# A change to a kernel

A Trainium2 kernel in raw Bass. Each change is traced through the code before it is run; then its result is given, and at the end why.

## The inputs

The reference program's inputs, by name, type and shape:

~~~text
x: float32 [64, 128, 256]
ctx_1024: float32 [64, 128, 256]
L0_attn_in_proj_w: float32 [1288, 256]
L0_attn_conv_w: float32 [768, 1, 4]
L0_attn_conv_b: float32 [768]
L0_attn_norm_w: float32 [512]
L0_attn_out_proj_w: float32 [256, 512]
L0_attn_dt_bias: float32 [8]
L0_attn_A_log: float32 [8]
L0_attn_D_param: float32 [8]
L0_xattn_Wq: float32 [256, 256]
L0_xattn_bq: float32 [256]
L0_xattn_Wk: float32 [256, 256]
L0_xattn_bk: float32 [256]
L0_xattn_Wv: float32 [256, 256]
L0_xattn_bv: float32 [256]
L0_xattn_Wo: float32 [256, 256]
L0_xattn_bo: float32 [256]
L0_ffn_wf: float32 [256, 256]
L0_ffn_uf: float32 [256, 256]
L0_ffn_bf: float32 [256]
L0_ffn_wi: float32 [256, 256]
L0_ffn_ui: float32 [256, 256]
L0_ffn_bi: float32 [256]
L0_ffn_wc: float32 [256, 256]
L0_ffn_uc: float32 [256, 256]
L0_ffn_bc: float32 [256]
L0_ffn_wo: float32 [256, 256]
L0_ffn_uo: float32 [256, 256]
L0_ffn_bo: float32 [256]
L0_ffn_in_c: float32 [256]
L1_attn_w_q: float32 [256, 256]
L1_attn_w_k: float32 [256, 64]
L1_attn_w_v: float32 [256, 64]
L1_attn_w_o: float32 [256, 256]
L1_attn_g: float32 [256]
L1_xattn_Wq: float32 [256, 256]
L1_xattn_bq: float32 [256]
L1_xattn_Wk: float32 [256, 256]
L1_xattn_bk: float32 [256]
L1_xattn_Wv: float32 [256, 256]
L1_xattn_bv: float32 [256]
L1_ffn_gate_w: float32 [8, 256]
L1_ffn_lb_bias: float32 [8]
L1_ffn_expert_gate_w: float32 [8, 128, 256]
L1_ffn_expert_up_w: float32 [8, 128, 256]
L1_ffn_expert_down_w: float32 [8, 256, 128]
L1_ffn_shared_gate_w: float32 [256, 256]
L1_ffn_shared_up_w: float32 [256, 256]
L1_ffn_shared_down_w: float32 [256, 256]
~~~

## The kernel

This version passes the check below. Parts that the changes do not touch are left out, as marked.

~~~python
from contextlib import ExitStack, contextmanager
import numpy as np
import concourse.bass as bass
from concourse import mybir
P = 128
D = 256
DI = 512
NH = 8
HD = 64
CONV = 4
XBC = DI + 2 * P
HEADS = 16
# ... lines 13 to 46 left out
SIGNALS = {
# ... lines 48 to 54 left out
    "layer0": """
# ... lines 56 to 58 left out
        m_cur m_xn m_tr m_xnT m_xbc m_raw m_tap m_conv2 m_conv m_z m_ztanh m_zg m_xtanh m_xbcs
        m_xtr m_g m_xt m_xdt m_xd m_gm m_cum m_rel m_exp m_M m_y m_yx m_y2 m_ss m_seed m_rs
# ... lines 61 to 87 left out
def decoder(nc, args, xo_dram, cum_dram, table, out):
# ... lines 89 to 95 left out
    with ExitStack() as stack:
        def sb(name, shape, dt=F32):
            return stack.enter_context(nc.sbuf_tensor(name, shape, dt))
        S = {name: stack.enter_context(nc.semaphore(name))
             for name in ["const_loaded"] + [f"x_loaded{c}" for c in range(8)]}
# ... lines 101 to 108 left out
        bank = [stack.enter_context(nc.psum_tensor(f"bank{k}", [P, 512], F32)) for k in range(8)]
        def past(count):
            return not isinstance(count, int) or count > 0
# ... lines 112 to 146 left out
        TAB = 3 * NH + 2
        tab = sb("tab", [P, NB * TAB])
        tab3 = tab[:, :].rearrange("p (b n) -> p b n", n=TAB)
        w_dt = sb("w_dt", [P, 2, NH])
# ... lines 151 to 177 left out
        expA = small_cols("expA", NH)
        dtb = small_cols("dtb", NH)
        dpar = small_cols("dpar", NH)
# ... lines 181 to 314 left out
        dt_stage = work[0:NH, 512:512 + D]
        bo2_in = work[:, 768:768 + D]
        CHUNK = max(1, NB // 8)
        with phase("consts") as block:
# ... lines 319 to 328 left out
            def _(e):
# ... lines 330 to 332 left out
                for c in range(2):
                    last = e.transpose(bank[4][:, c * NH:c * NH + NH], dt_stage[:, c * P:c * P + P],
                                       ident[0:NH, 0:NH])
# ... lines 336 to 338 left out
                for k in range(2):
                    last = mm3(e, bank[5][:, 0:D], (bvr[:, 0, k:k + 1].to_broadcast([P, P]),
                                                    bvr[:, 1, k:k + 1].to_broadcast([P, P])),
# ... lines 342 to 344 left out
            def _(e):
                for dst, src in ((cw, conv_w.rearrange("(j p) o k -> p j (o k)", p=P)),
# ... lines 347 to 358 left out
                                 (dt_stage, in_proj[DI + XBC:DI + XBC + NH, :])):
# ... lines 360 to 363 left out
                e.activation(w_dt[:, :, :], bank[4][:, 0:2 * NH].rearrange("p (k n) -> p k n", k=2), ACT.Copy)\
# ... lines 365 to 368 left out
            def _(e):
# ... lines 370 to 379 left out
                e.tensor_copy(d_state[:, :, :], inc.unsqueeze(2).to_broadcast([P, 2, P])).then_inc(S["start_state"], 1)
# ... lines 381 to 388 left out
        mean_all, rstd_all = tab3[:, :, 3 * NH], tab3[:, :, 3 * NH + 1]
# ... lines 390 to 392 left out
        def heads_of(a):
            return a.rearrange("p (b h) -> p b h", h=NH)
        with phase("steps") as block:
            @block.sync
            def _(e):
                e.wait_ge(S["p_kept"], 1)
                e.dma_start(cum_dram.rearrange("(k c) (h t) -> (c h) k t", k=NT // CR, h=NH),
# ... lines 400 to 402 left out
            def _(e):
# ... lines 404 to 429 left out
                def norm(b, k):
                    if past(b - 3): e.wait_ge(S["p_tr"], b - 3)
                    e.tensor_scalar(pxn[k], x_res[:, ds(b * D, D)], tab[:, ds(b * TAB + 3 * NH, 1)],
                                    tab[:, ds(b * TAB + 3 * NH + 1, 1)], ALU.subtract, ALU.mult)\
# ... lines 434 to 441 left out
                link(e.tensor_tensor(heads_of(v), heads_of(dt_bank[:, 0:NT]),
                                     dtb.unsqueeze(1).to_broadcast([P, NB, NH]), ALU.add))
# ... lines 444 to 447 left out
                e.tensor_copy(tab3[:, :, 2 * NH:3 * NH], heads_of(dt))
                link(e.tensor_tensor(heads_of(nd), heads_of(dt), expA.unsqueeze(1).to_broadcast([P, NB, NH]),
                                     ALU.mult))
                e.tensor_copy(tab3[:, :, 0:NH], heads_of(nd)).then_inc(S["p_nd"], 1)
                e.wait_ge(S["p_cum"], 1)
                e.tensor_copy(tab3[:, :, NH:2 * NH], heads_of(cum_bank[:, 0:NT]))
            @block.tensor
            def _(e):
# ... lines 456 to 461 left out
                def dt_of(b, k):
                    e.wait_ge(S["p_xnT"], b + 1)
                    for c in range(2):
                        last = e.matmul(dt_bank[:, ds(b * NH, NH)], pxT[k][:, c * P:c * P + P], w_dt[:, c, :],
# ... lines 466 to 507 left out
        m_xdt_ = wk(DI)
        m_xD = m_xt_
        m_E = wk(NH * P).rearrange("p (h t) -> p h t", t=P)
# ... lines 511 to 515 left out
        c_dec, c_dt = cur[:, NH:2 * NH], cur[:, 2 * NH:3 * NH]
# ... lines 517 to 534 left out
        def head_cols(blk, odd, g):
            return blk * NH + 2 * g + odd
        def attention_stage(pre, qT, kT, vx, kv_of, Pb, PT, rT, sc_banks, pt_bank, o_bank, o_free):
# ... lines 538 to 563 left out
            def inverse(e, b):
# ... lines 565 to 568 left out
                e.tensor_copy(a_wide.rearrange("p (h d) -> p h d", d=DH),
                              a_ri.unsqueeze(2).to_broadcast([P, HEADS, DH])).then_inc(S[pre + "_rinv"], 1)
# ... lines 571 to 619 left out
        with phase("layer0") as block:
            @block.sync
            def _(e):
                def load_sums(b):
                    if past(b): e.wait_ge(S["m_y"], 2 * b)
# ... lines 625 to 647 left out
            def _(e):
# ... lines 649 to 666 left out
                def m_tokens(b):
# ... lines 668 to 670 left out
                    last.then_inc(S["m_xtr"], 1)
                    e.matmul(bank[0][:, 0:P], m_acc[:, 4, :], m_acc[:, 5, :], start=True, stop=True)\
                        .then_inc(S["m_g"], 1)
                def m_mix(b, half):
                    e.wait_ge(S["m_M"], 2 * b + 1 + half)
                    if half == 0:
                        e.wait_ge(S["m_xdt"], b + 1)
                        e.wait_ge(S["m_gm"], b + 1)
                    for h in range(4 * half, 4 * half + 4):
                        last = e.matmul(bank[0][:, h * HD:h * HD + HD], m_E[:, h, :],
                                        m_xdt_[:, h * HD:h * HD + HD], start=True, stop=True)
                    last.then_inc(S["m_y"], 1)
# ... lines 683 to 753 left out
                        r_forget_input(b)
                    b = i - 3
                    if live(b):
                        att0["turn"](e, b, 0)
                        att0["scores"](e, b, 1)
                        att0["turn"](e, b, 1)
                    b = i - 1
                    if live(b):
                        m_tokens(b)
                    b = i - 5
                    if live(b):
                        r_candidate_out(b)
                    b = i - 3
                    if live(b):
                        att0["turn"](e, b, 2)
                    b = i - 1
                    if live(b):
                        m_mix(b, 0)
                        m_mix(b, 1)
                    b = i - 3
                    if live(b):
                        att0["turn"](e, b, 3)
                    b = i - 2
                    if live(b):
                        c_transpose(b)
                    b = i
                    if live(b):
                        m_transpose(b)
                    b = i - 3
                    if live(b):
                        att0["turn_inverse"](e, b)
                    b = i - 1
                    if live(b):
                        m_turn(b)
                    b = i - 2
                    if live(b):
                        c_project(b)
                    b = i - 3
                    if live(b):
                        att0["values"](e, b)
                    b = i
                    if live(b):
                        m_project(b)
                    b = i - 2
                    if live(b):
                        c_turn_qk(b)
                pipeline(e, 5, step)
            @block.scalar
            def _(e):
                def hi(pre, b, dst, src, *free):
                    e.wait_ge(S[pre + "_tr"], b + 1)
                    for user in free:
                        if past(b): e.wait_ge(S[user], b)
                    e.activation(dst, src, ACT.Copy).then_inc(S[pre + "_hi"], 1)
                def take_T(ready, b, dst, src, done, *free):
                    e.wait_ge(S[ready], b + 1)
                    for user in free:
                        if past(b): e.wait_ge(S[user], b)
                    e.activation(dst, src, ACT.Copy).then_inc(S[done], 1)
                def m_taps(b):
                    e.wait_ge(S["m_xbc"], b + 1)
                    if past(b): e.wait_ge(S["m_xbcs"], b)
                    if past(b): e.wait_ge(S["m_ytr"], b)
                    if past(b): e.wait_ge(S["m_ss"], b)
                    e.activation(m_raw_[:, 0:4, :], bank[1][:, :].rearrange("p (j t) -> p j t", t=P), ACT.Copy)
                    e.activation(m_raw_[:, 4:6, :], bank[0][:, 0:2 * P].rearrange("p (j t) -> p j t", t=P), ACT.Copy)\
                        .then_inc(S["m_raw"], 1)
                    e.wait_ge(S["m_raw"], b + 1)
                    if past(b): e.wait_ge(S["m_g"], b)
                    if past(b): e.wait_ge(S["m_xtr"], b)
                    for j in range(6):
                        last = e.activation(m_acc[:, j, :], m_raw_[:, j, :], ACT.Identity,
                                            bias=cb[:, j:j + 1], scale=cw[:, j, CONV - 1:CONV])
                    last.then_inc(S["m_tap"], 1)
                def m_gate(b):
                    e.wait_ge(S["m_z"], b + 1)
                    if past(b): e.wait_ge(S["m_y2"], b)
                    e.activation(m_zg_, bank[2][:, :], ACT.Tanh, scale=0.5).then_inc(S["m_ztanh"], 1)
                def m_silu(b):
                    e.wait_ge(S["m_conv"], b + 1)
                    e.activation(m_raw_, m_acc, ACT.Tanh).then_inc(S["m_xtanh"], 1)
# ... lines 835 to 841 stand in the diff
                    e.activation(m_E[:, 4 * half:4 * half + 4, :], m_E[:, 4 * half:4 * half + 4, :], ACT.Exp,
                                 scale=-1.0).then_inc(S["m_exp"], 1)
                def m_square(b):
                    e.wait_ge(S["m_y2"], b + 1)
                    if past(b): e.wait_ge(S["m_rs"], b)
                    e.activation(m_E[:, 0:4, :].rearrange("p h t -> p (h t)"), m_y_, ACT.Square, accum_out=m_ss_)\
                        .then_inc(S["m_ss"], 1)
                def m_yhi(b):
                    e.wait_ge(S["m_ytr"], b + 1)
                    if past(b): e.wait_ge(S["m_out"], b)
                    e.activation(m_yT[:, 0], bank[1][:, :].rearrange("p (k t) -> p k t", t=P), ACT.Copy)\
                        .then_inc(S["m_yhi"], 1)
                def c_values(b):
                    e.wait_ge(S["c_kb"], b + 1)
                    if past(b): e.wait_ge(S["c_pv"], b)
                    e.activation(c_vx.rearrange("p (h d) -> p h d", d=VX)[:, :, 0:DH], bank[5][:, D:2 * D].rearrange("p (h d) -> p h d", d=DH), ACT.Copy)\
                        .then_inc(S["c_v"], 1)
                def c_heads(b):
                    e.wait_ge(S["c_qtr"], b + 1)
                    if past(4 * b): e.wait_ge(S["c_sc"], 4 * b)
                    e.activation(c_kT_, bank[3][:, D:2 * D].rearrange("p (k t) -> p k t", k=2), ACT.Copy)\
                        .then_inc(S["c_kT"], 1)
                    for odd, mask in enumerate(c_masks):
                        e.activation(c_qT[:, odd], bank[3][:, 0:D].rearrange("p (k t) -> p k t", k=2),
                                     ACT.Copy, scale=mask).then_inc(S["c_qT"], 1)
                def c_ohi(b):
                    e.wait_ge(S["c_o"], b + 1)
                    if past(b): e.wait_ge(S["c_proj"], b)
                    e.activation(c_oT[:, 0], c_o_.rearrange("p (k t) -> p k t", k=2), ACT.Copy)\
                        .then_inc(S["c_ohi"], 1)
                def r_gates(b):
                    e.wait_ge(S["r_fi"], b + 1)
                    if past(b): e.wait_ge(S["r_d"], b)
                    for j in range(4):
                        e.activation(r_tfi_[:, j, :], bank[7][:, j * P:j * P + P], ACT.Tanh, scale=0.5,
                                     bias=gb[:, j:j + 1]).then_inc(S["r_tfi"], 1)
                def r_candidate(b):
                    e.wait_ge(S["r_go"], b + 1)
                    for j in range(2):
                        e.activation(r_tg_[:, j, :], bank[7][:, j * P:j * P + P], ACT.Tanh,
                                     bias=gb[:, 4 + j:5 + j]).then_inc(S["r_tg"], 1)
                    if past(16 * b): e.wait_ge(S["r_store"], 16 * b)
                    e.activation(r_xo_[:, :], bank[7][:, D:2 * D], ACT.Copy).then_inc(S["r_xo"], 1)
                def step(i):
                    b = i - 3
                    if live(b):
                        att0["exponents"](e, b, 2)
                        att0["exponents"](e, b, 3)
                        att0["take"](e, b, 2)
                    b = i - 5
                    if live(b):
                        r_candidate(b)
                    b = i - 3
                    if live(b):
                        att0["take"](e, b, 3)
                    b = i - 2
                    if live(b):
                        hi("c", b, c_T[:, 0], bank[3][:, :].rearrange("p (k t) -> p k t", k=4), "c_kv")
                    b = i - 3
                    if live(b):
                        att0["take_inverse"](e, b)
                    b = i - 1
                    if live(b):
                        m_square(b)
                    b = i
                    if live(b):
                        take_T("m_tr", b, m_xT, bank[0][:, 0:D].rearrange("p (k t) -> p k t", k=2), "m_xnT",
                               "m_xbc", "m_z")
                    b = i - 1
                    if live(b):
                        m_yhi(b)
                    b = i - 3
                    if live(b):
                        c_ohi(b)
                    b = i
                    if live(b):
                        m_exp(b, 0)
                    b = i - 2
                    if live(b):
                        c_values(b)
                        c_heads(b)
                    b = i
                    if live(b):
                        m_taps(b)
                    b = i - 4
                    if live(b):
                        take_T("r_tr", b, r_T, bank[7][:, 0:D].rearrange("p (k t) -> p k t", k=2), "r_xnT", "r_go")
                    b = i - 2
                    if live(b):
                        att0["exponents"](e, b, 0)
                    b = i
                    if live(b):
                        m_gate(b)
                        m_exp(b, 1)
                    b = i - 2
                    if live(b):
                        att0["exponents"](e, b, 1)
                    b = i
                    if live(b):
                        m_silu(b)
                    b = i - 2
                    if live(b):
                        att0["take"](e, b, 0)
                    b = i - 4
                    if live(b):
                        r_gates(b)
                    b = i - 2
                    if live(b):
                        att0["take"](e, b, 1)
                    b = i
                    if live(b):
                        m_tokens(b)
                pipeline(e, 5, step)
            @block.vector
            def _(e):
                def lo(pre, b, dst, src, high):
                    e.wait_ge(S[pre + "hi"], b + 1)
                    e.tensor_tensor(dst, src, high.bitcast(F32), ALU.subtract).then_inc(S[pre + "lo"], 1)
                def apply_norm(pre, b, dst, src, mean, rstd):
                    e.tensor_scalar(dst, src, mean, rstd, ALU.subtract, ALU.mult).then_inc(S[pre + "_xn"], 1)
                def m_current(b):
                    if past(b): e.wait_ge(S["m_rel"], 2 * b)
                    if past(b): e.wait_ge(S["m_xdt"], b)
                    e.tensor_scalar(cur, tab[:, ds(b * TAB, TAB)], 1.0, None, ALU.mult).then_inc(S["m_cur"], 1)
                    e.wait_ge(S["m_cur"], b + 1)
                    if past(b): e.wait_ge(S["m_tr"], b)
                    apply_norm("m", b, m_xn_, x_res[:, ds(b * D, D)], cur[:, 3 * NH:3 * NH + 1],
                               cur[:, 3 * NH + 1:3 * NH + 2])
                def m_convolve(b):
                    e.wait_ge(S["m_tap"], b + 1)
                    for k in range(1, CONV):
                        if k > 1:
                            e.wait_ge(S["m_conv2"], 2 * b + k - 1)
                        for j in range(6):
                            last = e.scalar_tensor_tensor(
                                out=m_acc[:, j, k:P], in0=m_raw_[:, j, 0:P - k],
                                scalar=cw[:, j, CONV - 1 - k:CONV - k], in1=m_acc[:, j, k:P],
                                op0=ALU.mult, op1=ALU.add)
                        last.then_inc(S["m_conv2" if k < CONV - 1 else "m_conv"], 1)
                def m_silu(b):
                    e.wait_ge(S["m_xtanh"], b + 1)
                    e.scalar_tensor_tensor(out=m_acc, in0=m_raw_, scalar=1.0, in1=m_acc,
                                           op0=ALU.add, op1=ALU.mult).then_inc(S["m_xbcs"], 1)
                def m_gate(b):
                    e.wait_ge(S["m_ztanh"], b + 1)
                    e.scalar_tensor_tensor(out=m_zg_, in0=m_zg_, scalar=1.0, in1=bank[2][:, :],
                                           op0=ALU.add, op1=ALU.mult).then_inc(S["m_zg"], 1)
                def m_masked(b):
# ... lines 990 to 995 stand in the diff
                    for h in range(4 * half, 4 * half + 4):
                        last = e.tensor_scalar(m_E[:, h, :], m_E[:, h, :], c_dec[:, h:h + 1], 0.0,
                                               ALU.subtract, ALU.max)
                    last.then_inc(S["m_rel"], 1)
                def m_weights(b, half):
                    e.wait_ge(S["m_exp"], 2 * b + 1 + half)
                    part = m_E[:, 4 * half:4 * half + 4, :]
                    if half == 0:
                        e.wait_ge(S["m_gm"], b + 1)
                    e.tensor_tensor(part, part, m_Gm.unsqueeze(1).to_broadcast([P, 4, P]), ALU.mult)\
                        .then_inc(S["m_M"], 1)
                def m_gated(b):
                    e.wait_ge(S["m_y"], 2 * b + 2)
                    e.wait_ge(S["m_xd"], b + 1)
                    e.wait_ge(S["m_zg"], b + 1)
                    if past(b): e.wait_ge(S["m_ytr"], b)
                    e.tensor_tensor(m_y_, bank[0][:, :], m_xD, ALU.add).then_inc(S["m_yx"], 1)
                    e.wait_ge(S["m_yx"], b + 1)
                    e.tensor_tensor(m_y_, m_y_, m_zg_, ALU.mult).then_inc(S["m_y2"], 1)
                def m_root(b):
                    e.wait_ge(S["m_ss"], b + 1)
                    e.tensor_scalar(m_ss_, m_ss_, float(4 * DI * EPS), None, ALU.add).then_inc(S["m_seed"], 1)
                    if past(b): e.wait_ge(S["m_x1"], b)
                    rsqrt_seed(e, "m", b, m_ss_, m_xh_, m_t_, m_r_)
                def m_ylow(b):
                    e.wait_ge(S["m_yhi"], b + 1)
                    e.tensor_tensor(m_yT[:, 1], bank[1][:, :].rearrange("p (k t) -> p k t", t=P),
                                    m_yT[:, 0].bitcast(F32), ALU.subtract).then_inc(S["m_ylo"], 1)
                def m_residual(b):
                    e.wait_ge(S["m_out"], b + 1)
                    e.wait_ge(S["m_rs"], b + 1)
                    e.scalar_tensor_tensor(out=x_res[:, ds(b * D, D)], in0=bank[2][:, 0:D], scalar=m_r_, in1=x_res[:, ds(b * D, D)],
                                           op0=ALU.mult, op1=ALU.add).then_inc(S["m_x1"], 1)
                def c_norm(b):
                    e.wait_ge(S["c_rs"], b + 1)
                    if past(b): e.wait_ge(S["c_tr"], b)
                    apply_norm("c", b, c_xn_, x_res[:, ds(b * D, D)], c_cols[1][:, 0:1], c_cols[5])
                def c_bias(b):
                    e.wait_ge(S["c_kv"], b + 1)
                    e.tensor_tensor(c_qk[:, D:2 * D], bank[5][:, 0:D], bqk_row[:, D:2 * D], ALU.add)\
                        .then_inc(S["c_kb"], 1)
                    e.tensor_tensor(c_qk[:, 0:D], bank[4][:, 0:D], bqk_row[:, 0:D], ALU.add).then_inc(S["c_qb"], 1)
                def c_rotate(b):
                    e.wait_ge(S["c_rot"], b + 1)
                    e.tensor_tensor(c_qk.rearrange("p (h d) -> p h d", d=DH), c_qk.rearrange("p (h d) -> p h d", d=DH),
                                    const[:, C_COS:C_COS + DH].unsqueeze(1).to_broadcast([P, 2 * HEADS, DH]),
                                    ALU.mult).then_inc(S["c_cos"], 1)
                    e.wait_ge(S["c_cos"], b + 1)
                    e.tensor_tensor(c_rot_, c_rot_, c_qk, ALU.add).then_inc(S["c_qr"], 1)
                def c_residual(b):
                    e.wait_ge(S["c_proj"], b + 1)
                    e.wait_ge(S["c_x1b"], b + 1)
                    e.tensor_tensor(x_res[:, ds(b * D, D)], bank[6][:, D:2 * D], x_res[:, ds(b * D, D)], ALU.add).then_inc(S["c_x2"], 1)
                def r_norm(b):
                    e.wait_ge(S["r_rs"], b + 1)
                    if past(b): e.wait_ge(S["r_tr"], b)
                    apply_norm("r", b, r_xn_, x_res[:, ds(b * D, D)], r_cols[1][:, 0:1], r_cols[5])
                def r_update(b):
                    e.wait_ge(S["r_tfi"], 4 * b + 4)
                    e.scalar_tensor_tensor(out=r_tfi_[:, 0:2, :], in0=r_tfi_[:, 0:2, :], scalar=1.0,
                                           in1=d_state[:, :, :], op0=ALU.add, op1=ALU.mult).then_inc(S["r_a"], 1)
                    e.wait_ge(S["r_tg"], 2 * b + 2)
                    e.scalar_tensor_tensor(out=r_tfi_[:, 2:4, :], in0=r_tfi_[:, 2:4, :], scalar=1.0,
                                           in1=r_tg_[:, :, :], op0=ALU.add, op1=ALU.mult).then_inc(S["r_b"], 1)
                    e.wait_ge(S["r_b"], b + 1)
                    e.scalar_tensor_tensor(out=d_state[:, :, :], in0=r_tfi_[:, 0:2, :], scalar=0.5,
                                           in1=r_tfi_[:, 2:4, :], op0=ALU.mult, op1=ALU.add)\
                        .then_inc(S["r_d"], 1)
                e.memset(c_vx, 0.0)
                def step(i):
                    b = i - 1
                    if live(b):
                        m_weights(b, 1)
                    b = i - 4
                    if live(b):
                        row_statistics(e, "r", b, x_res[:, ds(b * D, D)], r_cols, ("c_x2", b + 1))
                    b = i - 2
                    if live(b):
                        c_norm(b)
                    b = i
                    if live(b):
                        m_current(b)
                    b = i - 3
                    if live(b):
                        att0["inverse"](e, b)
                    b = i - 1
                    if live(b):
                        m_gated(b)
                    b = i - 2
                    if live(b):
                        lo("c_", b, c_T[:, 1], bank[3][:, :].rearrange("p (k t) -> p k t", k=4), c_T[:, 0])
                    b = i - 1
                    if live(b):
                        m_root(b)
                    b = i - 4
                    if live(b):
                        r_norm(b)
                    b = i - 1
                    if live(b):
                        m_ylow(b)
                    b = i - 2
                    if live(b):
                        c_bias(b)
                    b = i - 5
                    if live(b):
                        r_update(b)
                    b = i - 3
                    if live(b):
                        att0["normalise"](e, b, c_o_)
                    b = i - 2
                    if live(b):
                        c_rotate(b)
                    b = i
                    if live(b):
                        m_relative(b, 0)
                    b = i - 3
                    if live(b):
                        lo("c_o", b, c_oT[:, 1], c_o_.rearrange("p (k t) -> p k t", k=2), c_oT[:, 0])
                    b = i
                    if live(b):
                        m_relative(b, 1)
                    b = i - 1
                    if live(b):
                        m_residual(b)
                        row_statistics(e, "c", b, x_res[:, ds(b * D, D)], c_cols, ("m_x1", b + 1))
                    b = i - 2
                    if live(b):
                        att0["maximum"](e, b, 0)
                        att0["maximum"](e, b, 1)
                    b = i
                    if live(b):
                        m_convolve(b)
                        m_gate(b)
                        m_silu(b)
                    b = i - 3
                    if live(b):
                        c_residual(b)
                    b = i - 2
                    if live(b):
                        att0["maximum"](e, b, 2)
# ... lines 1136 to 1141 stand in the diff
            @block.gpsimd
            def _(e):
# ... lines 1144 to 1154 stand in the diff
                    e.wait_ge(S["c_kb"], b + 1)
                    e.wait_ge(S["c_qb"], b + 1)
                    if past(b): e.wait_ge(S["c_qtr"], b)
                    e.tensor_tensor(c_rot_.rearrange("p (h o d) -> p h o d", o=2, d=DH // 2),
                                    c_qk.rearrange("p (h o d) -> p h o d", o=2, d=DH // 2)[:, :, ::-1, :],
                                    const[:, C_SIN:C_SIN + DH].rearrange("p (o d) -> p o d", o=2).unsqueeze(1)
                                    .to_broadcast([P, 2 * HEADS, 2, DH // 2]), ALU.mult).then_inc(S["c_rot"], 1)
                def add_bias(b):
                    e.wait_ge(S["c_xn"], b + 1)
                    e.tensor_tensor(x_res[:, ds(b * D, D)], x_res[:, ds(b * D, D)], bo2_row, ALU.add).then_inc(S["c_x1b"], 1)
                def newton(pre, b, xh_, t_, y_):
                    rsqrt_newton(e, pre, b, xh_, t_, y_)
                def step(i):
                    b = i - 2
                    if live(b):
                        rotate(b)
                    b = i - 1
                    if live(b):
                        newton("m", b, m_xh_, m_t_, m_r_)
                    b = i - 3
                    if live(b):
                        add_bias(b)
                    b = i - 1
                    if live(b):
                        newton("c", b, *c_cols[3:])
                    b = i
                    if live(b):
                        scale_tokens(b)
                    b = i - 3
                    if live(b):
                        newton("r", b, *r_cols[3:])
                pipeline(e, 3, step)
        layer0_weights.close()
        w1r = sb("w1r", [P, 15360], F32R)
        w1p = sb("w1p", [P, 2048])
        w_sqkv = parts_view(w1r, 0, 2, D + 2 * KV * DH)
        w_so = parts_view(w1r, 1536, 2, D)
        w_gu = parts_view(w1r, 0, 2, 10 * 2 * P)
        w_dn = parts_view(w1r, 10240, 10, D)
        w_uo = plain_view(w1p, 0, 2, D)
        w_dq = plain_view(w1p, 512, 2, D)
        w_dk = plain_view(w1p, 1024, 2, D)
        w_dv = plain_view(w1p, 1536, 2, D)
        v_row, dbv_row = rows[:, 0:D], rows[:, D:2 * D]
        NQ = D + 2 * KV * DH
        qkv_stage = work[:, 0:2 * NQ].rearrange("p (k n) -> p k n", k=2)
        so_stage = work[:, 768:768 + 2 * D].rearrange("p (k n) -> p k n", k=2)
        gate_stage = work[0:E, 1280:1280 + D]
        jobs1 = []
        for r in range(2):
            jobs1 += [(uo[r * P:(r + 1) * P, :], D, plain(w_uo, r * P), 0.5, None),
                      (d_Wq[r * P:(r + 1) * P, :], D, plain(w_dq, r * P), 1.0, None),
                      (d_Wk[r * P:(r + 1) * P, :], D, plain(w_dk, r * P), 1.0, None),
                      (d_Wv[r * P:(r + 1) * P, :], D, plain(w_dv, r * P), 1.0, None)]
        w1 = weights("w1", work[:, 2048:6144], jobs1)
        with phase("between") as block:
            @block.sync
            def _(e):
                for dst, src in ((qkv_stage[:, :, 0:D], s_wq.rearrange("(k p) n -> p k n", p=P)),
                                 (qkv_stage[:, :, D:D + KV * DH], s_wk.rearrange("(k p) n -> p k n", p=P)),
                                 (qkv_stage[:, :, D + KV * DH:NQ], s_wv.rearrange("(k p) n -> p k n", p=P)),
                                 (so_stage, s_wo.rearrange("(k p) n -> p k n", p=P)),
                                 (gcol, s_g.rearrange("(j p) -> p j", p=P)),
                                 (dbq, d_bq.rearrange("(j p) -> p j", p=P)),
                                 (dbk, d_bk.rearrange("(j p) -> p j", p=P)),
                                 (dbv_row, d_bv.partition_broadcast(P)), (lbb, lb_bias.partition_broadcast(P)),
                                 (gate_stage, gate_w)):
                    with nc.allow_non_contiguous_dma(reason="small vectors, once"):
                        e.dma_start(dst, src).then_inc(S["l1_small"], 16)
                w1[0](e)
            @block.tensor
            def _(e):
                w1[1](e)
                e.wait_ge(S["l1_small"], 160)
                for c in range(2):
                    last = e.transpose(bank[4][:, c * E:c * E + E], gate_stage[:, c * P:c * P + P], ident[0:E, 0:E])
                last.then_inc(S["w1_tr"], 1)
                e.wait_ge(S["w1_lo"], len(jobs1))
                project32(e, bank[5][:, 0:D], d_state[:, :, :], w_uo, 2, 0, D).then_inc(S["b_v"], 1)
            @block.scalar
# ... lines 1235 to 1283 left out
        att1 = attention_stage("s", s_qT_, s_kT_.unsqueeze(1).to_broadcast([P, 2, P]), s_vx, lambda h: h % KV,
                               s_P, s_PT, s_rT_, [bank[2], bank[3]], bank[4], bank[1], "s_x4")
        with phase("layer1") as block:
# ... lines 1287 to 1503 left out
            def _(e):
# ... lines 1505 to 1524 left out
                def s_rotary(b):
# ... lines 1526 to 1528 left out
                    e.tensor_tensor(s_qr_[:, 0:D].rearrange("p (h d) -> p h d", d=DH),
                                    bank[0][:, 0:D].rearrange("p (h d) -> p h d", d=DH),
                                    rf.unsqueeze(1).to_broadcast([P, HEADS, DH]), ALU.mult).then_inc(S["s_qr"], 1)
                    for r in range(2):
                        n = D + r * KV * DH
                        last = e.tensor_tensor(s_qr_[:, n:n + KV * DH].rearrange("p (h d) -> p h d", d=DH),
                                               bank[0][:, D:D + KV * DH].rearrange("p (h d) -> p h d", d=DH),
                                               rf.unsqueeze(1).to_broadcast([P, KV, DH]), ALU.mult)
# ... lines 1537 to 1559 left out
                def g_norm(b):
                    e.wait_ge(S["g_rs"], b + 1)
                    e.tensor_scalar(tab[:, ds(b * TAB + 3 * NH, 1)], g_cols[1][:, 0:1], 1.0, None, ALU.mult)
                    e.tensor_scalar(tab[:, ds(b * TAB + 3 * NH + 1, 1)], g_cols[5], 1.0, None, ALU.mult)
# ... lines 1564 to 1660 left out
        with phase("route") as block:
# ... lines 1662 to 1675 left out
            def _(e):
# ... lines 1677 to 1682 left out
                def wide(a):
                    return a.unsqueeze(2).to_broadcast([P, NB, E])
                def first_of_max(s_, max_, first_):
                    link(e.tensor_reduce(max_, s_, AX.X, ALU.max))
                    link(e.tensor_tensor(t_tmp, s_, wide(max_), ALU.is_equal))
                    link(e.tensor_tensor(t_tmp, t_tmp, const[:, C_IOTA:C_IOTA + E].unsqueeze(1).to_broadcast([P, NB, E]),
# ... lines 1689 to 1712 left out
                e.tensor_tensor(coef, t_first, t_mean[:, 0:E].unsqueeze(1).to_broadcast([P, NB, E]), ALU.mult)\
# ... lines 1714 to 1734 left out
        with phase("experts") as block:
# ... lines 1736 to 1826 left out
            def _(e):
                def norm(b, k):
# ... lines 1829 to 1831 left out
                    e.tensor_scalar(f_xn_[k], x_res[:, ds(b * D, D)], tab[:, ds(b * TAB + 3 * NH, 1)],
                                    tab[:, ds(b * TAB + 3 * NH + 1, 1)], ALU.subtract, ALU.mult)\
# ... lines 1834 to 1894 left out
def kernel(**inputs):
# ... lines 1896 to 1908 left out
    cum = nc.dram_tensor("decay_sums", (shape[0], NH * P), F32, kind="Internal").ap()
# ... lines 1910 to 1912 left out
~~~

## The check

Each version is built for the chip and then run in the instruction-level simulator with its race detector on. The run must end, and the outputs must be finite and agree with the reference within bounds. A version can fail by a data race, a semaphore race, a deadlock, NaN or inf, wrong values, a read of memory that it has not written, or a refusal by the build. The simulator fills memory that was never written with NaN and refuses most reads of bytes that still belong to an earlier tile.

## Change 1, to the kernel above

~~~diff
--- before.py
+++ after.py
@@ -835,7 +835,6 @@
                 def m_tokens(b):
                     e.wait_ge(S["m_xtr"], b + 1)
                     if past(b): e.wait_ge(S["m_yx"], b)
-                    if past(b): e.wait_ge(S["m_xdt"], b)
                     e.activation(m_xt_, bank[1][:, :], ACT.Copy).then_inc(S["m_xt"], 1)
                 def m_exp(b, half):
                     e.wait_ge(S["m_rel"], 2 * b + 1 + half)
@@ -990,6 +989,13 @@
                     e.wait_ge(S["m_g"], b + 1)
                     if past(b): e.wait_ge(S["m_M"], 2 * b)
                     e.tensor_tensor(m_Gm, bank[0][:, 0:P], upper, ALU.mult).then_inc(S["m_gm"], 1)
+                def m_scale(b):
+                    e.wait_ge(S["m_xtr"], b + 1)
+                    e.wait_ge(S["m_cur"], b + 1)
+                    if past(2 * b): e.wait_ge(S["m_y"], 2 * b)
+                    e.tensor_tensor(m_xdt_.rearrange("p (h d) -> p h d", d=HD),
+                                    bank[1][:, :].rearrange("p (h d) -> p h d", d=HD),
+                                    c_dt.unsqueeze(2).to_broadcast([P, NH, HD]), ALU.mult).then_inc(S["m_xdt"], 1)
                 def m_relative(b, half):
                     e.wait_ge(S["m_cum"], 16 * (b + 1))
                     e.wait_ge(S["m_cur"], b + 1)
@@ -1136,6 +1142,7 @@
                         att0["maximum"](e, b, 3)
                     b = i
                     if live(b):
+                        m_scale(b)
                         m_masked(b)
                         m_weights(b, 0)
                 pipeline(e, 5, step)
@@ -1144,11 +1151,6 @@
                 def scale_tokens(b):
                     x3 = m_xt_.rearrange("p (h d) -> p h d", d=HD)
                     e.wait_ge(S["m_xt"], b + 1)
-                    e.wait_ge(S["m_cur"], b + 1)
-                    if past(2 * b): e.wait_ge(S["m_y"], 2 * b)
-                    e.tensor_tensor(m_xdt_.rearrange("p (h d) -> p h d", d=HD), x3,
-                                    c_dt.unsqueeze(2).to_broadcast([P, NH, HD]), ALU.mult).then_inc(S["m_xdt"], 1)
-                    e.wait_ge(S["m_xdt"], b + 1)
                     e.tensor_tensor(m_xD.rearrange("p (h d) -> p h d", d=HD), x3,
                                     dpar.unsqueeze(2).to_broadcast([P, NH, HD]), ALU.mult).then_inc(S["m_xd"], 1)
                 def rotate(b):
~~~

### Trace

1. Hunks in order.
   - ACT `m_tokens` loses `wait_ge(S["m_xdt"], b)`; it reads `bank[1][:, :]` and writes `m_xt_`.
   - A new vector `m_scale` waits on `m_xtr`, `m_cur` and `m_y`, reads `bank[1]` and `c_dt`, writes `m_xdt_` and increments `m_xdt`.
   - Vector `step` calls `m_scale(b)` before `m_masked(b)`.
   - GpSimd `scale_tokens` loses the `m_xdt_` product, its waits on `m_cur`, `m_y` and `m_xdt`, and its increment. It keeps the in-place product into `m_xD = m_xt_`.

2. Is the dropped ACT wait needed? It guarded `m_xt_` against the old GpSimd product, which is gone. The remaining users are the in-place `m_xD` write and `m_gated`. For b=1, ACT waits `m_yx` >= 1; `m_yx` 1 comes from `m_gated(0)`, which waited `m_xd` >= 1. The overwrite of `m_xt_` is therefore ordered.

3. `m_xdt_` and `cur`. At b=0 the `m_y` wait is skipped; at b=1 it asks for 2, which both halves of `m_mix(0)` give; at a middle b=5 it asks for 10. The old products have been consumed before each overwrite. `c_dt` lies in `cur`, guarded by `m_cur` >= b+1. `m_current(b)` waits `m_xdt` >= b, now met by the vector engine's own increment, so `cur` is not replaced early. Only one place now increments `m_xdt`, once per block, so the counts in `m_mix` (b+1) and `m_current` (b) still fit.

4. Could the move deadlock? Vector at step i=b waits `m_xtr` b+1, which the PE gives in `m_tokens(b)` at its step b+1. The following `m_masked(b)` already waits `m_g` b+1, raised right after `m_xtr` in the same PE function. `m_y` 2b was awaited earlier in the same vector step by `m_gated(b-1)`. For the last b the same holds, so there is no new cycle.

5. Operand legality: `m_scale` has one PSUM input (`bank[1]`, [128, 8, 64], viewed from 512 fp32) and one SBUF input (`c_dt` broadcast to the same shape), with its output in SBUF. The rule of at most one PSUM tensor input on VectorE holds, and GpSimd touches no PSUM.

6. Who else touches `bank[1]` at that moment? ACT `m_tokens(b)` has `wait_ge(S["m_xtr"], b + 1)` and then reads all 512 columns on 128 partitions. Vector `m_scale(b)` has the same wait and reads the same bank and partitions. Does any other wait order them? `m_scale` waits only `m_cur` (vector's own) and `m_y` 2b (block b-1), neither of which covers `m_xt` b+1. `m_tokens` waits only `m_yx` b besides, again block b-1, so it does not follow `m_xdt` b+1. For b=0 both reach the bank on `m_xtr` >= 1 alone; for b=5, both on `m_xtr` >= 6; the last block is the same.

7. Does read against read matter? The Trainium skill's PSUM page says two different engines on one bank and quadrant at once raise `PSUM_COLLISION`, with a ScalarE read against a VectorE read included, and that colliding readers mostly get wrong data. The passing code serialises such a pair: `c_values` reads `bank[5][:, D:2 * D]` only after `wait_ge(S["c_kb"], b + 1)`, the mark of vector's read of `bank[5][:, 0:D]`, although no data passes through it. Before the change only ACT read these tokens from `bank[1]`, with GpSimd working from the SBUF copy. So the new pair is an unordered bank conflict.

8. Later writers of `bank[1]`: `m_yhi` shows it reused for transposed y after `m_ytr`. The lines of `m_turn` are left out. Y itself needs `m_mix` (after `m_xdt`) and `m_gated` (after `m_xd`, hence `m_xt`), so both reads precede `m_y2`. The printed lines show no further fault. In `scale_tokens` the in-place product keeps its `m_xt` wait.

9. Weighing: values, counts and progress hold up. The one fault is the unordered ACT and vector access to `bank[1]`, present from the first block on. The forecast is a report of a PSUM bank conflict; the remaining doubt is whether the race detector counts two reads.

Verdict before the run: it fails with a data race (chance of passing: 13 in 100).

### Result

The version failed with a data race.

~~~text
PsumBankConflict: PSUM bank conflict (core 0): DVE READ(bank1) and the earlier Activation READ(bank1) both use PSUM bank 1, partitions 0-31, and nothing orders them: the earlier instruction is Activation instruction #133 and engine DVE is only synchronized with Activation instructions through #132.
Prior Instruction I-2433 : ACT Activation wait:S[m_xtr]>=1 out=[dt.float32@work_set+2048:[[11664, 128], [1, 512]]] in=[dt.float32@bank1_set:[[512, 128], [1, 512]], 0, 1, 0] func=ActivationFunctionType.Copy  update:S[m_xt]++1
Current Instruction I-3211 : DVE TensorTensor wait:S[m_cur]>=1 out=[dt.float32@work_set+2560:[[11664, 128], [1, 512]]] in=[dt.float32@bank1_set:[[512, 128], [1, 512]], dt.float32@tiny_set+16:[[96, 128], [1, 8], [0, 64]]] op=AluOpType.mult  update:S[m_xdt]++1
~~~

## Trying a fix

Steps 6 and 7 found this fault: Activation #133 is `m_tokens`, released by `m_xtr` >= 1, and the DVE TensorTensor is `m_scale`, both reading `bank[1]`. The repair can place DVE's read after Activation's, which the existing mark `m_xt` >= b+1 supplies.

~~~diff
--- before.py
+++ after.py
@@ -991,5 +991,5 @@
                     e.tensor_tensor(m_Gm, bank[0][:, 0:P], upper, ALU.mult).then_inc(S["m_gm"], 1)
                 def m_scale(b):
-                    e.wait_ge(S["m_xtr"], b + 1)
+                    e.wait_ge(S["m_xt"], b + 1)
                     e.wait_ge(S["m_cur"], b + 1)
                     if past(2 * b): e.wait_ge(S["m_y"], 2 * b)
~~~

ACT raises `m_xt` only when its read of `bank[1]` is complete, and that read followed `m_xtr`, so the wait also covers the PE write. New risk is a cycle: vector now waits for the end of ACT step b. The printed ACT lines before `m_tokens` need vector marks from before `m_scale`; the left-out attention waits likely agree. The next `m_xt` increment follows `m_yx` b+1, hence this wait. Chance of passing: 90 in 100.

The patched version passed the check.

The run confirms that the `m_xt` wait orders the two reads of `bank[1]`, and that the left-out attention waits, on which the forecast guessed, close no cycle in the simulator; the patched version was not run on a chip. The patch cures the fault. The product stays on the vector engine, reading PSUM; what it gives up is that `m_scale` can no longer start before ACT's copy has ended.

## Why change 1 failed

The rule comes from the message and from the Trainium skill's PSUM page alike: two engines that use one bank and quadrant must be ordered, reads included. Before the change the GpSimd product followed the ACT copy by its `m_xt` wait and read only `m_xt_` in SBUF, so no second reader met ACT at the bank.

A run of the failing version on a chip could go wrong: the page measured a ScalarE read against a VectorE read raising `PSUM_COLLISION`, with wrong data for the readers, when the accesses overlap. This kernel on a chip: not run.

The trace in hindsight. Steps 6 and 7 decided it and hold. Step 9's open doubt, "whether the race detector counts two reads", is settled: it does. Step 8 found no further fault, and the patched version passed. Step 8's account of how `bank[1]` is reused rested partly on the unprinted `m_turn`.

To carry over. When a change moves an operand's source from an SBUF copy to the PSUM bank itself, list every engine that reads or writes that bank in the same 32-partition quadrants and find the wait, or the chain of waits, that orders each pair of accesses by different engines, two reads included. Two readers that wait on the same producer count are not ordered against each other by it.
